# Mamba mixer: the per-token B coefficients that the Vector engine's scale step reads are moved into spare columns of the identity's PSUM bank

A Trainium2 kernel in raw Bass, reviewed for correctness before it was run.

## The reference

~~~python
import numpy as np
import jax
import jax.numpy as jnp
def _softmax(x, axis=-1):
    return jax.nn.softmax(x, axis=axis)
def _gelu(x):
    return jax.nn.gelu(x, approximate=True)
def _silu(x):
    return jax.nn.silu(x)
def _sigmoid(x):
    return jax.nn.sigmoid(x)
def _layernorm(x, axis=-1, eps=1e-05):
    m = jnp.mean(x, axis=axis, keepdims=True)
    v = jnp.var(x, axis=axis, keepdims=True)
    return (x - m) / jnp.sqrt(v + eps)
def _scatter_add(tgt, idx, src, axis=0):
    return tgt.at[idx].add(src)
def _segment_sum(src, seg, n):
    return jax.ops.segment_sum(src, seg, n)
kernel_name = 'mk_hybrid_d1_jaxref_r4_85708f'
def setup_inputs(seed: int=0):
    np.random.seed(seed)
    _w = jnp.asarray
    def _L0_attn_a_setup():
        import jax, jax.numpy as jnp
        import numpy as np
        import math
        B, S, D = (2, 1024, 256)
        key = jax.random.key(seed)
        ks = jax.random.split(key, 8)
        s = 1.0 / math.sqrt(D)
        return {'x': jax.random.normal(ks[0], (B, S, D), dtype=jnp.float32), 'Wq': jax.random.normal(ks[1], (D, D), dtype=jnp.float32) * s, 'bq': jax.random.normal(ks[2], (D,), dtype=jnp.float32) * s, 'Wk': jax.random.normal(ks[3], (D, D), dtype=jnp.float32) * s, 'bk': jax.random.normal(ks[4], (D,), dtype=jnp.float32) * s, 'Wv': jax.random.normal(ks[5], (D, D), dtype=jnp.float32) * s, 'bv': jax.random.normal(ks[6], (D,), dtype=jnp.float32) * s, 'phase_bias': jnp.zeros((D,), dtype=jnp.float32)}
    _L0_attn_a_in = _L0_attn_a_setup()
    def _L0_attn_b_setup():
        import jax, jax.numpy as jnp
        import numpy as np
        from jax import lax
        B_, L, DM = (2, 512, 256)
        DI, N, K, R = (512, 16, 4, 64)
        EPS = 1e-05
        def _rmsnorm(x, w, eps=EPS):
            var = jnp.mean(x * x, axis=-1, keepdims=True)
            return x * lax.rsqrt(var + eps) * w
        def _causal_depthwise_conv(u, conv_w, conv_b):
            lhs = jnp.transpose(u, (0, 2, 1))
            lhs = jnp.pad(lhs, ((0, 0), (0, 0), (K - 1, 0)))
            rhs = conv_w[:, None, :]
            out = lax.conv_general_dilated(lhs, rhs, window_strides=(1,), padding='VALID', dimension_numbers=('NCH', 'OIH', 'NCH'), feature_group_count=DI)
            return jnp.transpose(out, (0, 2, 1)) + conv_b
        def _mamba_mixer(h, in_proj_w, conv_w, conv_b, x_proj_w, dt_proj_w, dt_proj_b, A_log, D, out_proj_w):
            xz = h @ in_proj_w
            u, z = jnp.split(xz, 2, axis=-1)
            u = jax.nn.silu(_causal_depthwise_conv(u, conv_w, conv_b))
            xdbl = u @ x_proj_w
            dt_r = xdbl[..., :R]
            Bm = xdbl[..., R:R + N]
            Cm = xdbl[..., R + N:]
            dt = jax.nn.softplus(dt_r @ dt_proj_w + dt_proj_b)
            A = -jnp.exp(A_log)
            def step(hst, inp):
                dt_t, B_t, C_t, u_t = inp
                dA = jnp.exp(dt_t[..., None] * A)
                dBu = dt_t[..., None] * B_t[:, None, :] * u_t[..., None]
                hst = dA * hst + dBu
                y = jnp.einsum('bdn,bn->bd', hst, C_t)
                return (hst, y)
            xs = (jnp.swapaxes(dt, 0, 1), jnp.swapaxes(Bm, 0, 1), jnp.swapaxes(Cm, 0, 1), jnp.swapaxes(u, 0, 1))
            h0 = jnp.zeros((u.shape[0], DI, N), dtype=u.dtype)
            _, ys = lax.scan(step, h0, xs)
            y = jnp.swapaxes(ys, 0, 1) + u * D
            y = y * jax.nn.silu(z)
            return y @ out_proj_w
        key = jax.random.key(seed)
        ks = jax.random.split(key, 12)
        w = lambda k, s: jax.random.normal(k, s, dtype=jnp.float32) * 0.02
        inp = {'x': jax.random.normal(ks[0], (B_, L, DM), dtype=jnp.float32), 'hormone_vectors': jax.random.normal(ks[1], (B_, 64), dtype=jnp.float32), 'norm_w': jnp.ones((DM,), dtype=jnp.float32), 'in_proj_w': w(ks[2], (DM, 2 * DI)), 'conv_w': w(ks[3], (DI, K)), 'conv_b': jnp.zeros((DI,), dtype=jnp.float32), 'x_proj_w': w(ks[4], (DI, R + 2 * N)), 'dt_proj_w': w(ks[5], (R, DI)), 'dt_proj_b': jax.random.uniform(ks[6], (DI,), dtype=jnp.float32, minval=-4.0, maxval=-2.0), 'A_log': jnp.log(jnp.broadcast_to(jnp.arange(1, N + 1, dtype=jnp.float32), (DI, N))), 'D': jnp.ones((DI,), dtype=jnp.float32), 'out_proj_w': w(ks[7], (DI, DM))}
        return inp
    _L0_attn_b_in = _L0_attn_b_setup()
    def _L0_ffn_setup():
        import jax, jax.numpy as jnp
        import numpy as np
        SL, BS, HS = (512, 4, 256)
        FF = 1024
        E, RANK, TOPK = (8, 64, 2)
        key = jax.random.key(seed)
        ks = jax.random.split(key, 7)
        s = 0.02
        return {'x': jax.random.normal(ks[0], (SL, BS, HS), jnp.float32), 'expert_weights': jax.random.uniform(ks[1], (SL * BS, TOPK), jnp.float32), 'expert_indices': jax.random.randint(ks[2], (SL * BS, TOPK), 0, E).astype(jnp.int32), 'w1_A': jax.random.normal(ks[3], (E * RANK, HS), jnp.float32) * s, 'w1_B': jax.random.normal(ks[4], (E * RANK, FF), jnp.float32) * s, 'w2_A': jax.random.normal(ks[5], (E * RANK, FF), jnp.float32) * s, 'w2_B': jax.random.normal(ks[6], (E * RANK, HS), jnp.float32) * s}
    _L0_ffn_in = _L0_ffn_setup()
    _d = {'L0_attn_a_x': _L0_attn_a_in['x'], 'L0_attn_a_Wq': _L0_attn_a_in['Wq'], 'L0_attn_a_bq': _L0_attn_a_in['bq'], 'L0_attn_a_Wk': _L0_attn_a_in['Wk'], 'L0_attn_a_bk': _L0_attn_a_in['bk'], 'L0_attn_a_Wv': _L0_attn_a_in['Wv'], 'L0_attn_a_bv': _L0_attn_a_in['bv'], 'L0_attn_a_phase_bias': _L0_attn_a_in['phase_bias'], 'L0_attn_b_hormone_vectors': _L0_attn_b_in['hormone_vectors'], 'L0_attn_b_norm_w': _L0_attn_b_in['norm_w'], 'L0_attn_b_in_proj_w': _L0_attn_b_in['in_proj_w'], 'L0_attn_b_conv_w': _L0_attn_b_in['conv_w'], 'L0_attn_b_conv_b': _L0_attn_b_in['conv_b'], 'L0_attn_b_x_proj_w': _L0_attn_b_in['x_proj_w'], 'L0_attn_b_dt_proj_w': _L0_attn_b_in['dt_proj_w'], 'L0_attn_b_dt_proj_b': _L0_attn_b_in['dt_proj_b'], 'L0_attn_b_A_log': _L0_attn_b_in['A_log'], 'L0_attn_b_D': _L0_attn_b_in['D'], 'L0_attn_b_out_proj_w': _L0_attn_b_in['out_proj_w'], 'L0_ffn_expert_weights': _L0_ffn_in['expert_weights'], 'L0_ffn_expert_indices': _L0_ffn_in['expert_indices'], 'L0_ffn_w1_A': _L0_ffn_in['w1_A'], 'L0_ffn_w1_B': _L0_ffn_in['w1_B'], 'L0_ffn_w2_A': _L0_ffn_in['w2_A'], 'L0_ffn_w2_B': _L0_ffn_in['w2_B']}
    _x0 = _d['L0_attn_a_x']
    _d['L0_attn_a_x'] = jax.random.normal(jax.random.fold_in(jax.random.key(seed), 1), (16, 512, 256), dtype=_x0.dtype)
    del _x0
    return _d
def reference(L0_attn_a_x, L0_attn_a_Wq, L0_attn_a_bq, L0_attn_a_Wk, L0_attn_a_bk, L0_attn_a_Wv, L0_attn_a_bv, L0_attn_a_phase_bias, L0_attn_b_hormone_vectors, L0_attn_b_norm_w, L0_attn_b_in_proj_w, L0_attn_b_conv_w, L0_attn_b_conv_b, L0_attn_b_x_proj_w, L0_attn_b_dt_proj_w, L0_attn_b_dt_proj_b, L0_attn_b_A_log, L0_attn_b_D, L0_attn_b_out_proj_w, L0_ffn_expert_weights, L0_ffn_expert_indices, L0_ffn_w1_A, L0_ffn_w1_B, L0_ffn_w2_A, L0_ffn_w2_B):
    def _L0_attn_a_ref(x, Wq, bq, Wk, bk, Wv, bv, phase_bias):
        import jax, jax.numpy as jnp
        import numpy as np
        import math
        B, S, D = (2, 1024, 256)
        d = x.shape[-1]
        wavelengths = jnp.arange(1, d + 1, dtype=jnp.float32) * (2.0 * math.pi / d)
        inv_wl = 1.0 / (wavelengths + 1e-08)
        Q = jnp.einsum('bsd,ed->bse', x, Wq) + bq
        K = jnp.einsum('bsd,ed->bse', x, Wk) + bk
        V = jnp.einsum('bsd,ed->bse', x, Wv) + bv
        theta_q = Q * inv_wl + phase_bias
        theta_k = K * inv_wl + phase_bias
        sim = jnp.einsum('bsd,btd->bst', jnp.cos(theta_q), jnp.cos(theta_k)) + jnp.einsum('bsd,btd->bst', jnp.sin(theta_q), jnp.sin(theta_k))
        weights = jax.nn.softmax(sim / math.sqrt(d), axis=-1)
        return jnp.einsum('bst,btd->bsd', weights, V)
    def _L0_attn_b_ref(x, hormone_vectors, norm_w, in_proj_w, conv_w, conv_b, x_proj_w, dt_proj_w, dt_proj_b, A_log, D, out_proj_w):
        import jax, jax.numpy as jnp
        import numpy as np
        from jax import lax
        B_, L, DM = (2, 512, 256)
        DI, N, K, R = (512, 16, 4, 64)
        EPS = 1e-05
        def _rmsnorm(x, w, eps=EPS):
            var = jnp.mean(x * x, axis=-1, keepdims=True)
            return x * lax.rsqrt(var + eps) * w
        def _causal_depthwise_conv(u, conv_w, conv_b):
            lhs = jnp.transpose(u, (0, 2, 1))
            lhs = jnp.pad(lhs, ((0, 0), (0, 0), (K - 1, 0)))
            rhs = conv_w[:, None, :]
            out = lax.conv_general_dilated(lhs, rhs, window_strides=(1,), padding='VALID', dimension_numbers=('NCH', 'OIH', 'NCH'), feature_group_count=DI)
            return jnp.transpose(out, (0, 2, 1)) + conv_b
        def _mamba_mixer(h, in_proj_w, conv_w, conv_b, x_proj_w, dt_proj_w, dt_proj_b, A_log, D, out_proj_w):
            xz = h @ in_proj_w
            u, z = jnp.split(xz, 2, axis=-1)
            u = jax.nn.silu(_causal_depthwise_conv(u, conv_w, conv_b))
            xdbl = u @ x_proj_w
            dt_r = xdbl[..., :R]
            Bm = xdbl[..., R:R + N]
            Cm = xdbl[..., R + N:]
            dt = jax.nn.softplus(dt_r @ dt_proj_w + dt_proj_b)
            A = -jnp.exp(A_log)
            def step(hst, inp):
                dt_t, B_t, C_t, u_t = inp
                dA = jnp.exp(dt_t[..., None] * A)
                dBu = dt_t[..., None] * B_t[:, None, :] * u_t[..., None]
                hst = dA * hst + dBu
                y = jnp.einsum('bdn,bn->bd', hst, C_t)
                return (hst, y)
            xs = (jnp.swapaxes(dt, 0, 1), jnp.swapaxes(Bm, 0, 1), jnp.swapaxes(Cm, 0, 1), jnp.swapaxes(u, 0, 1))
            h0 = jnp.zeros((u.shape[0], DI, N), dtype=u.dtype)
            _, ys = lax.scan(step, h0, xs)
            y = jnp.swapaxes(ys, 0, 1) + u * D
            y = y * jax.nn.silu(z)
            return y @ out_proj_w
        del hormone_vectors
        h = _rmsnorm(x, norm_w)
        return x + _mamba_mixer(h, in_proj_w, conv_w, conv_b, x_proj_w, dt_proj_w, dt_proj_b, A_log, D, out_proj_w)
    def _L0_ffn_ref(x, expert_weights, expert_indices, w1_A, w1_B, w2_A, w2_B):
        import jax, jax.numpy as jnp
        import numpy as np
        SL, BS, HS = (512, 4, 256)
        FF = 1024
        E, RANK, TOPK = (8, 64, 2)
        sl, bs, hs = x.shape
        T = sl * bs
        top_k = expert_indices.shape[-1]
        flat_e = expert_indices.reshape(-1)
        flat_w = expert_weights.reshape(-1)
        order = jnp.argsort(flat_e, stable=True)
        bin_ids = flat_e[order]
        tok = order // top_k
        xr = x.reshape(T, hs)[tok]
        w1A = w1_A.reshape(E, RANK, hs)
        w1B = w1_B.reshape(E, RANK, FF)
        w2A = w2_A.reshape(E, RANK, FF)
        w2B = w2_B.reshape(E, RANK, hs)
        out = jnp.zeros_like(xr)
        for e in range(E):
            mask = (bin_ids == e).astype(xr.dtype)[:, None]
            h = jax.nn.gelu(xr @ w1A[e].T @ w1B[e], approximate=False)
            ye = h @ w2A[e].T @ w2B[e]
            out = out + mask * ye
        y = jnp.zeros((T, hs), xr.dtype).at[tok].add(flat_w[order][:, None] * out)
        return y.reshape(sl, bs, hs)
    x = L0_attn_a_x
    x = x + _L0_attn_a_ref(_layernorm(x, axis=-1), L0_attn_a_Wq, L0_attn_a_bq, L0_attn_a_Wk, L0_attn_a_bk, L0_attn_a_Wv, L0_attn_a_bv, L0_attn_a_phase_bias)
    x = x + _L0_ffn_ref(_layernorm(x, axis=-1), L0_ffn_expert_weights, L0_ffn_expert_indices, L0_ffn_w1_A, L0_ffn_w1_B, L0_ffn_w2_A, L0_ffn_w2_B)
    x = x + _L0_attn_b_ref(_layernorm(x, axis=-1), L0_attn_b_hormone_vectors, L0_attn_b_norm_w, L0_attn_b_in_proj_w, L0_attn_b_conv_w, L0_attn_b_conv_b, L0_attn_b_x_proj_w, L0_attn_b_dt_proj_w, L0_attn_b_dt_proj_b, L0_attn_b_A_log, L0_attn_b_D, L0_attn_b_out_proj_w)
    x = x + _L0_ffn_ref(_layernorm(x, axis=-1), L0_ffn_expert_weights, L0_ffn_expert_indices, L0_ffn_w1_A, L0_ffn_w1_B, L0_ffn_w2_A, L0_ffn_w2_B)
    return x
_drawn_inputs = setup_inputs
def setup_inputs(seed=0):
    import zlib
    import numpy as np
    out = dict(_drawn_inputs(seed))
    spreads = {'L0_attn_a_phase_bias': (0.0, 2.0),
     'L0_attn_b_norm_w': (1.0, 0.6),
     'L0_attn_b_conv_b': (0.0, 0.8),
     'L0_attn_b_D': (1.0, 0.6)}
    factors = {'L0_attn_a_Wq': 3.324,
     'L0_attn_a_bq': 31.794,
     'L0_attn_a_Wk': 3.159,
     'L0_attn_a_bk': 34.061,
     'L0_attn_b_in_proj_w': 8.0,
     'L0_attn_b_conv_w': 8.0,
     'L0_attn_b_x_proj_w': 8.0,
     'L0_attn_b_dt_proj_w': 8.0,
     'L0_attn_b_dt_proj_b': 8.0,
     'L0_attn_b_A_log': 8.0,
     'L0_attn_b_out_proj_w': 8.0,
     'L0_ffn_expert_weights': 8.0,
     'L0_ffn_w1_A': 8.0,
     'L0_ffn_w1_B': 8.0,
     'L0_ffn_w2_A': 8.0,
     'L0_ffn_w2_B': 8.0}
    for name, (base, spread) in spreads.items():
        noise = np.random.default_rng([zlib.crc32(name.encode()), seed]).standard_normal(out[name].shape)
        drawn = base * np.exp(spread * noise) if base else spread * noise
        out[name] = jnp.asarray(drawn.astype(out[name].dtype))
    for name, factor in factors.items():
        out[name] = (out[name] * factor).astype(out[name].dtype)
    return out
~~~

## The kernel before

This version passed the check below.

Parts that the change does not touch are left out, as marked.

~~~python
import concourse.bass as bass
from concourse import mybir
from contextlib import ExitStack
import math
import numpy as np
F32 = mybir.dt.float32
I32 = mybir.dt.int32
F32R = mybir.dt.float32r
ALU = mybir.AluOpType
ACT = mybir.ActivationFunctionType
P = 128
EPS = 1e-5
class Step:
    def __init__(self, base, j, items):
        self.base, self.j, self.items = base, j, items
    def has(self, o):
        return not isinstance(self.base, int) or 0 <= 2 * self.base + self.j + o < self.items
    def reuses(self, o):
        return not isinstance(self.base, int) or 2 * self.base + self.j + o >= 2
    def item(self, o):
        return 2 * self.base + (self.j + o)
    def half(self, o):
# ... lines 23 to 34 left out
def attention(nc, x, wqkT, wvT, bqk, bv, phase, inv_wl, ident, x1):
    NB, S, D = x.shape
    TT, KT = S // P, D // P
    NF = 2 * KT
    MAGIC = 1.5 * 2.0 ** 23
    C1 = 6.28125
    C2 = 2.0 * math.pi - C1
    PI_IN = 3.1415925
    with ExitStack() as ctx:
        def sb(name, shape, dt=F32):
            return ctx.enter_context(nc.sbuf_tensor("a_" + name, shape, dt))
        def sem(name):
            return ctx.enter_context(nc.semaphore("a_" + name))
# ... lines 48 to 79 left out
        ps_t = [ctx.enter_context(nc.psum_tensor(f"a_ps_t{r}", [P, 512], F32)) for r in range(2)]
        ring = [ctx.enter_context(nc.psum_tensor(f"a_ring{r}", [P, 512], F32)) for r in range(2)]
        ps_s = [ctx.enter_context(nc.psum_tensor(f"a_ps_s{r}", [P, 512], F32)) for r in range(2)]
        ps_o = [ctx.enter_context(nc.psum_tensor(f"a_ps_o{r}", [P, 512], F32)) for r in range(2)]
# ... lines 84 to 114 left out
        def _(sp):
            sp.dma_start(id_sb[:, :], ident).then_inc(w_loaded, 16)
            sp.dma_start(w_raw[:, :, 0:2 * D], wqkT.rearrange("(k p) e -> p k e", p=P)).then_inc(w_loaded, 16)
            sp.dma_start(w_raw[:, :, 2 * D:3 * D], wvT.rearrange("(k p) e -> p k e", p=P)).then_inc(w_loaded, 16)
            sp.dma_start(b_v[:, :], bv.to_broadcast([P, D])).then_inc(w_loaded, 16)
            sp.dma_start(bqk_c[:, :], bqk).then_inc(w_loaded, 16)
            sp.dma_start(wl_c[:, :], inv_wl).then_inc(w_loaded, 16)
# ... lines 122 to 156 left out
        def _(dve):
# ... lines 158 to 168 left out
            def emit(st):
# ... lines 170 to 175 left out
                if st.has(1):
# ... lines 177 to 179 left out
                    for v in range(2):
                        dve.wait_ge(ring_full[v], 3 * b + 3)
                        nc.vector.tensor_tensor(vals[h][:, 2 * v:2 * v + 2, 0:D],
                                                ring[v][:, :].rearrange("p (t d) -> p t d", d=D),
                                                b_v[:, :].unsqueeze(1).to_broadcast([P, 2, D]),
                                                ALU.add).then_inc(ring_free[v], 1)
                    for r in range(2):
# ... lines 187 to 253 left out
        def _(act):
            act.wait_ge(shift_set, 5)
            def emit(st):
# ... lines 257 to 273 left out
                if st.has(1):
# ... lines 275 to 284 left out
                    nc.scalar.activation(trig[:, NF:2 * NF, :], cos_in[:, :, :], ACT.Sin, bias=half_pi[:, 0:1],
                                         scale=-1.0).then_inc(trig_in_used, 1)
                    nc.scalar.activation(trig_hi[h][:, 0:NF, :], trig[:, 0:NF, :], ACT.Copy)\
                        .then_inc(trig_high, 1)
                    act.wait_ge(trig_in_used, 3 * b + 3)
                    nc.scalar.activation(trig_hi[h][:, NF:2 * NF, :], trig[:, NF:2 * NF, :], ACT.Copy)\
                        .then_inc(trig_high, 1)
            run_steps(act, emit, NB, 3)
# ... lines 293 to 358 left out
AXIS = mybir.AxisListType
ROUTE = {}
def expert_ffn(nc, tag, x, weights, indices, experts, w1aT, w1b, w2aT, w2b, ident):
    D = x.shape[2]
    TOK, TOPK = weights.shape
    ER, FF = w1b.shape
    E = experts.shape[1]
    R = ER // E
    TS = 256
    HS = TS // P
    NT, KT, FT = TOK // P, D // P, FF // P
    NC = TOPK * NT
    MT = (TOK * TOPK + E * (TS - 1)) // TS
    NH = MT * HS
    QF = FT // 2
    MAGIC = 1.5 * 2.0 ** 23
    XR = 4
    YG = 4
    xf = x.rearrange("b s d -> (b s) d")
    first = "slots" not in ROUTE
    if first:
        ROUTE["slots"] = nc.dram_tensor("r_slots", [P, NH], I32, kind="Internal").ap()
        ROUTE["places"] = nc.dram_tensor("r_places", [P, NC], I32, kind="Internal").ap()
        ROUTE["owner"] = nc.dram_tensor("r_owner", [1, MT], I32, kind="Internal").ap()
    held = []
    y_rows = nc.dram_tensor(tag + "y_rows", [MT * TS, D], F32, kind="Internal").ap()
    with ExitStack() as ctx:
        def sb(name, shape, dt=F32):
            return ctx.enter_context(nc.sbuf_tensor(tag + name, shape, dt))
        def sem(name):
            held.append(nc.alloc_semaphore(tag + name))
            return held[-1]
        def psum(name, shape):
            return ctx.enter_context(nc.psum_tensor(tag + name, shape, F32))
# ... lines 393 to 438 left out
        if first:
            with ExitStack() as one:
                r_step, r_pairs, r_list, r_stored = (sem(n) for n in ("r_step", "r_pairs", "r_list", "r_stored"))
                def rt(name, shape, dt=F32):
                    return one.enter_context(nc.sbuf_tensor(tag + "r_" + name, shape, dt))
# ... lines 444 to 478 left out
                def _(dve):
# ... lines 480 to 489 left out
                    for k in range(TOPK):
                        nc.vector.tensor_tensor(hit[:, k, :, :], ex_sb[:, :].unsqueeze(1).to_broadcast([P, NT, E]),
                                                g_f[:, :, k:k + 1].to_broadcast([P, NT, E]),
                                                ALU.is_equal).then_inc(r_step, 1)
                    dve.wait_ge(r_step, 8)
# ... lines 495 to 524 left out
                    nc.vector.tensor_tensor(place_e[:, :, :], place_e[:, :, :],
                                            base[:, :].unsqueeze(1).to_broadcast([P, NC, E]),
                                            ALU.add).then_inc(r_step, 1)
                    dve.wait_ge(r_step, 20)
# ... lines 529 to 534 left out
                    nc.vector.scalar_tensor_tensor(out=token[:, :], in0=run[:, 0:NT], scalar=float(P),
                                                   in1=ps_t[:, 0, 0:1].to_broadcast([P, NT]), op0=ALU.mult,
                                                   op1=ALU.add).then_inc(r_step, 1)
                    dve.wait_ge(r_step, 22)
# ... lines 539 to 546 left out
                    nc.vector.scalar_tensor_tensor(out=row_lo[:, :], in0=row_hi[:, :], scalar=-float(P),
                                                   in1=place[:, :], op0=ALU.mult, op1=ALU.add).then_inc(r_step, 1)
                    nc.vector.tensor_tensor(is_hi[:, :, :], run[:, 0:NH].unsqueeze(1).to_broadcast([P, NC, NH]),
                                            row_hi[:, :].unsqueeze(2).to_broadcast([P, NC, NH]),
                                            ALU.is_equal).then_inc(r_step, 1)
                    dve.wait_ge(r_step, 28)
                    nc.vector.tensor_tensor(is_lo[:, :, :], run[:, :].unsqueeze(1).to_broadcast([P, NC, P]),
                                            row_lo[:, :].unsqueeze(2).to_broadcast([P, NC, P]),
                                            ALU.is_equal).then_inc(r_step, 1)
                    for k in range(TOPK):
                        part = is_hi[:, k * NT:(k + 1) * NT, :]
                        nc.vector.tensor_tensor(part, part, token[:, :].unsqueeze(2).to_broadcast([P, NT, NH]),
                                                ALU.mult).then_inc(r_step, 1)
                    nc.vector.tensor_tensor(passed[:, :, :], ends[:, :].unsqueeze(1).to_broadcast([P, MT, E]),
                                            run[:, 0:MT].unsqueeze(2).to_broadcast([P, MT, E]),
                                            ALU.is_le).then_inc(r_step, 1)
                    dve.wait_ge(r_step, 32)
# ... lines 564 to 751 left out
        def _(act):
            def high(j):
                act.wait_ge(a_full, j + 1)
                if j >= 2:
                    act.wait_ge(up_done, 2 * j - 2)
                nc.scalar.activation(a_split[j % 2][:, :], ps_a[:, j % 2, :], ACT.Copy).then_inc(a_high, 1)
            def bend(j, q):
                act.wait_ge(up_done, 2 * j + q + 1)
# ... lines 760 to 762 left out
            def y_out(j):
                act.wait_ge(y_full, j + 1)
                if j >= 2:
                    act.wait_ge(y_stored[j % 2], 16 * (j // 2))
                nc.scalar.activation(y_sb[j % 2][:, :, :], ps_y[:, :, :], ACT.Copy).then_inc(y_ready, 1)
            def split(j):
                e = act.value_load(owner[0:1, j:j + 1], min_val=0, max_val=E - 1)
                if j >= 2:
                    act.wait_ge(up_done, 2 * j - 2)
                nc.scalar.activation(s_hi[j % 2][:, :], w_1b[:, bass.ds(e, 1), :].rearrange("p a f -> p (a f)"),
                                     ACT.Copy).then_inc(s_high, 1)
            if not first:
                act.wait_ge(r_loaded, 64)
# ... lines 776 to 867 left out
def mamba(nc, x_in, out, w_in, conv_w, conv_b, norm_w, w_x, w_dt, b_dt, a_log, d_skip, w_out,
          pick_bc, sum_n, ident):
    NB, S, D = x_in.shape
    DI = w_out.shape[0]
    K = conv_w.shape[2]
    R = w_dt.shape[0]
    RX = w_x.shape[1]
    N = (RX - R) // 2
    TT, KT, CT = S // P, D // P, DI // P
    CH, Q = 32, P // 32
    G = N // Q
    NP = N // 2
    UN = CT * NP
    PAD = K - 1
    RING = 4
    SR = 2
    TURNS = {
# ... lines 885 to 909 left out
    BANK = {(kind, k): n % 2 for n, (kind, k, _) in enumerate(order)}
    BEFORE = {(kind, k): order[n - 2] if n >= 2 else (*order[n - 2][:2], order[n - 2][2] - 1)
              for n, (kind, k, _) in enumerate(order)}
    assert len(order) % 2 == 0
    with ExitStack() as ctx:
        def sb(name, shape, dt=F32):
            return ctx.enter_context(nc.sbuf_tensor("m_" + name, shape, dt))
        def sem(name):
            return ctx.enter_context(nc.semaphore("m_" + name))
        def psum(name, shape):
            return ctx.enter_context(nc.psum_tensor("m_" + name, shape, F32))
        win = sb("win", [P, KT, 2 * DI])
        wx = sb("wx", [P, CT, RX])
        wdt = sb("wdt", [RX + 1, DI])
        wout = sb("wout", [P, CT, D])
        cw = sb("cw", [P, CT, K])
        cb = sb("cb", [P, CT])
        tap = sb("tap", [P, CT, K, P])
        nw = sb("nw", [P, KT])
        dsk = sb("dsk", [P, CT])
        aneg = sb("aneg", [P, CT, N])
        id_sb = sb("ident", [P, P])
        neg_half = sb("neg_half", [P, TT])
        minus = sb("minus", [P, TT])
        eps = sb("eps", [P, TT])
        xin = sb("xin", [P, TT, D])
        xw = sb("xw", [P, TT, D])
        stats = sb("stats", [P, TT, 6])
        mv = sb("mv", [P, TT, 2])
        rstd = sb("rstd", [P, TT])
        rrms = sb("rrms", [P, TT])
        res_scale = sb("res_scale", [P, TT])
        res_shift = sb("res_shift", [P, TT])
        h_scale = sb("h_scale", [P, TT])
        h_shift = sb("h_shift", [P, TT])
        hT = sb("hT", [P, KT, S])
        up = sb("up", [P, 2, PAD + S])
        xd = sb("xd", [RX + 1, S])
        bt = [sb(f"bt{h}", [P, N, TT]) for h in range(2)]
        sp_a = sb("sp_a", [P, S])
        sp_e = sb("sp_e", [P, S])
        sp_l = sb("sp_l", [P, S])
        dt_sb = sb("dt", [P, CT, S])
        du_sb = sb("du", [P, 2, S])
        duT = sb("duT", [P, CT, TT, P])
        u_sb = [sb(f"u{h}", [P, CT, S]) for h in range(2)]
        z_sb = [sb(f"z{h}", [P, CT, S]) for h in range(2)]
        bdiag = sb("bdiag", [P, NP // 2, 2 * TT, P])
        duB = sb("duB", [P, SR, 2, TT, P])
        c_all = sb("c_all", [P, NP, 2, S])
        decay = sb("decay", [P, RING, 2, S])
        state = sb("state", [P, RING, 2, S])
        y_sb = sb("y", [P, TT, P])
        ps_d = [psum(f"ps_d{r}", [P, 2, S]) for r in range(2)]
        ps_y = psum("ps_y", [P, TT, P])
        ps_i = psum("ps_i", [P, S])
        ps_f = [psum(f"ps_f{r}", [P, S]) for r in range(2)]
        c_rows = nc.dram_tensor("m_c_rows", [N, S], F32, kind="Internal").ap()
        w_loaded = sem("w_loaded")
        set_up = sem("set_up")
        consts_set = sem("consts_set")
        a_ready = sem("a_ready")
        a_neg = sem("a_neg")
        id_ready = sem("id_ready")
        xin_loaded = sem("xin_loaded")
        mv_done = sem("mv_done")
        norm_step = sem("norm_step")
        norm_ready = sem("norm_ready")
        res_made = sem("res_made")
        res_stored = sem("res_stored")
        xh_ready = sem("xh_ready")
        t_full, hT_ready = sem("t_full"), sem("hT_ready")
        u_full, up_ready = sem("u_full"), sem("up_ready")
        v_full, u_ready = sem("v_full"), sem("u_ready")
        z_full, z_ready = sem("z_full"), sem("z_ready")
        x_full, xd_ready = sem("x_full"), sem("xd_ready")
        b_full, bt_ready = sem("b_full"), sem("bt_ready")
        dt_full, dt_part = sem("dt_full"), sem("dt_part")
        du_full, duT_ready = sem("du_full"), sem("duT_ready")
        y_full, gated = sem("y_full"), sem("gated")
        o_full, o_added = sem("o_full"), sem("o_added")
        skipped = sem("skipped")
        sp_abs, sp_exp, sp_sum, sp_log, sp_back = (sem(n) for n in ("sp_abs", "sp_exp", "sp_sum", "sp_log", "sp_back"))
        sp_fix, dt_ready = sem("sp_fix"), sem("dt_ready")
        du_ready = sem("du_ready")
        c_stored = sem("c_stored")
        c_loaded = [sem(f"c_loaded{n}") for n in range(NP)]
        b_ready = sem("b_ready")
        scaled = sem("scaled")
        decay_ready = sem("decay_ready")
        drive_full = sem("drive_full")
        scanned = sem("scanned")
        weighed = sem("weighed")
        summed = sem("summed")
        y_out = sem("y_out")
        res_back = sem("res_back")
        stored = sem("stored")
        NW = 12 + DI // CH
        OVER = {"T": (hT_ready, KT), "U": (up_ready, CT), "V": (u_ready, CT), "Z": (z_ready, CT),
                "X": (xd_ready, 1), "B": (bt_ready, 1), "DT": (dt_part, CT), "DU": (duT_ready, CT),
                "Y": (gated, CT), "O": (o_added, 2)}
        def rows(t, b):
            return t[bass.ds(b, 1), :, :].rearrange("a (t p) d -> p (a t) d", p=P)
        def f_bank(kind, k):
            return ps_f[BANK[kind, k]]
        block = ctx.enter_context(nc.Block())
        @block.sync
        def _(sp):
            for dst, src in ((id_sb[:, :], ident), (win[:, :, :], w_in.rearrange("(k p) e -> p k e", p=P)),
                             (wx[:, :, :], w_x.rearrange("(k p) e -> p k e", p=P)),
                             (wdt[0:R, :], w_dt), (wout[:, :, :], w_out.rearrange("(k p) e -> p k e", p=P)),
                             (cw[:, :, :], conv_w), (cb[:, :], conv_b), (nw[:, :], norm_w),
                             (dsk[:, :], d_skip)):
                sp.dma_start(dst, src).then_inc(w_loaded, 16)
            for c in range(CT):
                sp.dma_start(wdt[RX:RX + 1, c * P:(c + 1) * P], b_dt[:, c:c + 1].rearrange("p c -> c p"),
                             allow_slow_non_contiguous=True).then_inc(w_loaded, 16)
            for blk in range(DI // CH):
                p0 = CH * (blk % Q)
                for q in range(Q):
                    sp.dma_start(aneg[p0:p0 + CH, blk // Q, G * q:G * q + G],
                                 a_log[:, blk, :].rearrange("(c q) g -> c q g", q=Q)[:, q, :]).then_inc(w_loaded, 16)
            def count(v):
                return v if isinstance(v, int) else sp.snap(v)
            def c_pair(st, o, n):
                b = st.item(o)
# ... lines 1036 to 1133 left out
            run_steps(pool, emit, NB, 2, 1)
        @block.vector
        def _(dve):
            dve.wait_ge(w_loaded, 16 * (9 + CT + Q * (DI // CH)))
            nc.vector.memset(neg_half[:, :], -0.5).then_inc(consts_set, 1)
            nc.vector.memset(minus[:, :], -1.0).then_inc(consts_set, 1)
            nc.vector.memset(eps[:, :], EPS).then_inc(consts_set, 1)
            nc.vector.memset(wdt[R:RX, :], 0.0).then_inc(set_up, 1)
            nc.vector.memset(xd[RX:RX + 1, :], 1.0).then_inc(set_up, 1)
            nc.vector.memset(up[:, :, 0:PAD], 0.0).then_inc(set_up, 1)
            nc.vector.memset(decay[:, :, :, 0:1], 0.0).then_inc(set_up, 1)
            for c in range(CT):
                for k in range(K):
                    nc.vector.tensor_scalar(tap[:, c, k, :], id_sb[:, :], cw[:, c, k:k + 1], None,
                                            ALU.mult).then_inc(set_up, 1)
            nc.vector.tensor_copy(ps_i[:, 0:P], id_sb[:, :]).then_inc(id_ready, 1)
            dve.wait_ge(id_ready, 1)
            dve.wait_ge(a_ready, 1)
            nc.vector.tensor_scalar(aneg[:, :, :], aneg[:, :, :], -1.0, None, ALU.mult).then_inc(a_neg, 1)
            def dt_relu(st, o, k):
                b = st.item(o)
                n = CT * b + k
                dve.wait_ge(sp_exp, n + 1)
                if st.has(o - 1):
                    dve.wait_ge(decay_ready, UN * b - UN + NP * (k + 1))
                nc.vector.scalar_tensor_tensor(out=dt_sb[:, k, :], in0=f_bank("DT", k)[:, :], scalar=0.0,
                                               in1=sp_e[:, :], op0=ALU.max, op1=ALU.add).then_inc(dt_part, 1)
            def y_read(st, o, c):
                b = st.item(o)
                dve.wait_ge(summed, UN * b + NP * (c + 1))
                if c or st.has(o - 1):
                    dve.wait_ge(y_full, CT * b + c)
                nc.vector.tensor_copy(y_sb[:, :, :], ps_y[:, :, :]).then_inc(y_out, 1)
            def gate(st, o, c):
                h, b = st.half(o), st.item(o)
                n = CT * b + c
                f = f_bank("Y", c)
                dve.wait_ge(y_full, n + 1)
                nc.vector.scalar_tensor_tensor(out=f[:, :], in0=u_sb[h][:, c, :], scalar=dsk[:, c:c + 1],
                                               in1=f[:, :], op0=ALU.mult, op1=ALU.add).then_inc(skipped, 1)
                dve.wait_ge(skipped, n + 1)
                dve.wait_ge(z_ready, n + 1)
                nc.vector.tensor_tensor(z_sb[h][:, c, :], f[:, :], z_sb[h][:, c, :], ALU.mult).then_inc(gated, 1)
            def scale(st, o, i):
                h, b = st.half(o), st.item(o)
                c, n, r = i // NP, i % NP, i // 2 % SR
                if n == 0:
                    dve.wait_ge(duT_ready, CT * b + c + 1)
                if i == 0:
                    dve.wait_ge(bt_ready, b + 1)
                if i >= 2 * SR or st.has(o - 1):
                    dve.wait_ge(drive_full, UN * b + i - 2 * SR + 1)
                nc.vector.tensor_tensor(duB[:, r, :, :, :], duT[:, c, :, :].unsqueeze(1).to_broadcast([P, 2, TT, P]),
                                        bt[h][:, 2 * n:2 * n + 2, :].unsqueeze(3).to_broadcast([P, 2, TT, P]),
                                        ALU.mult).then_inc(scaled, 1)
            def diagonal(st, o, n):
                h, b = st.half(o), st.item(o)
                dve.wait_ge(bt_ready, b + 1)
                if st.has(o - 1):
                    dve.wait_ge(drive_full, UN * b - NP + n + 1)
                nc.vector.tensor_tensor(bdiag[:, n // 2, :, :], ps_i[:, 0:P].unsqueeze(1).to_broadcast([P, 2 * TT, P]),
                                        bt[h][:, 2 * n:2 * n + 2, :].rearrange("p n t -> p (n t)").unsqueeze(2)
                                        .to_broadcast([P, 2 * TT, P]), ALU.mult).then_inc(b_ready, 1)
            def emit(st):
                for i in range(UN):
                    if st.has(0):
                        g = UN * st.item(0) + i
                        r = i % RING
                        dve.wait_ge(decay_ready, g + 1)
                        dve.wait_ge(drive_full, g + 1)
                        if i >= RING or st.has(-1):
                            dve.wait_ge(summed, g - RING + 1)
                        nc.vector.tensor_tensor_scan(state[:, r, :, :].rearrange("p n t -> p (n t)"),
                                                     decay[:, r, :, :].rearrange("p n t -> p (n t)"),
                                                     ps_d[i % 2][:, :, :].rearrange("p n t -> p (n t)"), 0.0,
                                                     ALU.mult, ALU.add).then_inc(scanned, 1)
                    if i % 2 and i + 3 < UN and st.has(0):
                        scale(st, 0, i + 3)
                    if i % 2 and i + 3 >= UN and st.has(1):
                        scale(st, 1, i + 3 - UN)
                    if i == 1 and st.has(-1):
                        y_read(st, -1, 3)
                    if i in (9, 17, 25) and st.has(0):
                        y_read(st, 0, (i - 9) // 8)
                    if i == 0 and st.has(0):
                        diagonal(st, 0, NP - 1)
                    if i == 2 and st.has(0):
                        dt_relu(st, 0, 3)
                    if i == 4 and st.has(-1):
                        gate(st, -1, 3)
                    if i in (6, 7) and st.has(-1):
                        b, v = st.item(-1), i - 6
                        dve.wait_ge(res_back, 16 * (b + 1))
                        dve.wait_ge(o_full, 2 * b + v + 1)
                        nc.vector.tensor_tensor(xw[:, 2 * v:2 * v + 2, :], xw[:, 2 * v:2 * v + 2, :],
                                                f_bank("O", v)[:, :].rearrange("p (t d) -> p t d", d=D),
                                                ALU.add).then_inc(o_added, 1)
                    if i in (12, 20, 28) and st.has(0):
                        gate(st, 0, (i - 12) // 8)
                    if i == 14 and st.has(2):
                        b = st.item(2)
                        dve.wait_ge(xin_loaded, 16 * (b + 1))
                        if st.has(1):
                            dve.wait_ge(norm_ready, 4 * b)
                        for t in range(TT):
                            nc.vector.bn_stats(stats[:, t, :], xin[:, t, :])
                        dve.drain()
                        for t in range(TT):
                            ins = nc.vector.bn_aggr(mv[:, t, :], stats[:, t, :])
                        ins.then_inc(mv_done, 1)
                    if i in (17, 20, 24) and st.has(1):
                        dt_relu(st, 1, (17, 20, 24).index(i))
                    if i in (26, 28, 30) and st.has(1):
                        diagonal(st, 1, i - 25)
            run_steps(dve, emit, NB, 2, 1)
        @block.scalar
        def _(act):
            act.wait_ge(w_loaded, 16 * (9 + CT + Q * (DI // CH)))
            nc.scalar.preload_act_table_set("exp_and_others")
            nc.scalar.activation(aneg[:, :, :], aneg[:, :, :], ACT.Exp).then_inc(a_ready, 1)
            act.wait_ge(a_neg, 1)
            act.wait_ge(set_up, 4)
            def decays(st, o, i):
                b = st.item(o)
                c, r = i // NP, i % RING
                if i % NP == 0:
                    act.wait_ge(dt_ready, CT * b + c + 1)
                if i >= RING or st.has(o - 1):
                    act.wait_ge(scanned, UN * b + i - RING + 1)
                for j in range(2):
                    n = 2 * (i % NP) + j
                    ins = nc.scalar.activation(decay[:, r, j, 1:S], dt_sb[:, c, 1:S], ACT.Exp,
                                               scale=aneg[:, c, n:n + 1])
                ins.then_inc(decay_ready, 1)
            def softplus(st, o, k):
                b = st.item(o)
                n = CT * b + k
                f = f_bank("DT", k)
                act.wait_ge(dt_full, n + 1)
                if k or st.has(o - 1):
                    act.wait_ge(dt_ready, n)
                nc.scalar.activation(sp_a[:, :], f[:, :], ACT.Abs).then_inc(sp_abs, 1)
                act.wait_ge(sp_abs, n + 1)
                nc.scalar.activation(sp_e[:, :], sp_a[:, :], ACT.Exp, scale=-1.0).then_inc(sp_exp, 1)
                act.wait_ge(sp_exp, n + 1)
                nc.scalar.activation(sp_a[:, :], sp_e[:, :], ACT.Identity, bias=1.0).then_inc(sp_sum, 1)
                act.wait_ge(sp_sum, n + 1)
                nc.scalar.activation(sp_l[:, :], sp_a[:, :], ACT.Ln).then_inc(sp_log, 1)
                nc.scalar.preload_act_table_set("exp_and_others")
                nc.scalar.activation(sp_a[:, :], sp_a[:, :], ACT.Identity, bias=-1.0).then_inc(sp_back, 1)
            def to_duT(st, o, c):
                b = st.item(o)
                act.wait_ge(du_full, CT * b + c + 1)
                if st.has(o - 1):
                    act.wait_ge(drive_full, UN * b - UN + NP * (c + 1))
                nc.scalar.activation(duT[:, c, :, :].rearrange("p t d -> p (t d)"), f_bank("DU", c)[:, :],
                                     ACT.Copy).then_inc(duT_ready, 1)
            def silu(st, dst, kind, full, done, pair):
                h, b = st.half(1), st.item(1)
                for c in pair:
                    act.wait_ge(full, CT * b + c + 1)
                    if st.reuses(1) and kind == "V":
# ... lines 1296 to 1299 left out
                    nc.scalar.activation(dst[h][:, c, :], f_bank(kind, c)[:, :], ACT.Silu,
                                         bias=bias).then_inc(done, 1)
                nc.scalar.preload_act_table_set("exp_and_others")
            def emit(st):
                for i in range(UN):
                    if i < UN - 2 and st.has(0):
                        decays(st, 0, i + 2)
                    if i >= UN - 2 and st.has(1):
                        decays(st, 1, i + 2 - UN)
                    if i == 0 and st.has(1):
                        h, b = st.half(1), st.item(1)
                        for k in range(KT):
                            act.wait_ge(t_full, KT * b + k + 1)
                            if k == 0 and st.has(0):
                                act.wait_ge(z_full, CT * b)
                            nc.scalar.activation(hT[:, k, :], f_bank("T", k)[:, :], ACT.Copy,
                                                 scale=nw[:, k:k + 1]).then_inc(hT_ready, 1)
                    if i == 1 and st.has(0):
                        softplus(st, 0, 3)
                    if i in (1, 2, 5, 6) and st.has(1):
                        b, c = st.item(1), (1, 2, 5, 6).index(i)
                        act.wait_ge(u_full, CT * b + c + 1)
                        if c >= 2:
                            act.wait_ge(v_full, CT * b + c - 1)
                        elif st.has(0):
                            act.wait_ge(v_full, CT * (b - 1) + c + 3)
                        nc.scalar.activation(up[:, c % 2, PAD:PAD + S], f_bank("U", c)[:, :],
                                             ACT.Copy).then_inc(up_ready, 1)
                    if i in (4, 8) and st.has(1):
                        silu(st, u_sb, "V", v_full, u_ready, (0, 1) if i == 4 else (2, 3))
                    if i in (10, 13) and st.has(1):
                        silu(st, z_sb, "Z", z_full, z_ready, (0, 1) if i == 10 else (2, 3))
                    if i == 6 and st.has(0):
                        to_duT(st, 0, 3)
                    if i == 11 and st.has(1):
                        b = st.item(1)
                        act.wait_ge(x_full, b + 1)
                        if st.has(0):
                            act.wait_ge(c_stored, 16 * Q * b)
                            act.wait_ge(weighed, UN * b - UN + NP)
                            act.wait_ge(dt_full, CT * b)
                        nc.scalar.activation(xd[0:RX, :], f_bank("X", 0)[0:RX, :], ACT.Copy).then_inc(xd_ready, 1)
                    if i == 14 and st.has(1):
                        b = st.item(1)
                        act.wait_ge(b_full, b + 1)
                        if st.reuses(1):
                            act.wait_ge(b_ready, NP // 2 * (b - 1))
                            act.wait_ge(scaled, UN // 2 * (b - 1))
                        f = f_bank("B", 0)[:, 0:TT * RX].rearrange("p (t r) -> p r t", r=RX)[:, R:R + N, :]
                        nc.scalar.activation(bt[st.half(1)][:, :, :].rearrange("p (q g) t -> p q g t", q=Q),
                                             f.rearrange("p (g q) t -> p q g t", q=Q), ACT.Copy).then_inc(bt_ready, 1)
                    if i in (16, 19, 23) and st.has(1):
                        softplus(st, 1, (16, 19, 23).index(i))
                    if i in (21, 25, 29) and st.has(1):
                        to_duT(st, 1, (i - 21) // 4)
                    if i == 17 and st.has(2):
                        b = st.item(2)
                        act.wait_ge(norm_ready, 4 * (b + 1))
                        if st.has(-1):
                            act.wait_ge(stored, 16 * (b - 2))
                        if st.has(1):
                            act.wait_ge(res_stored, 16 * b)
                        for t in range(TT):
                            ins = nc.scalar.activation(xw[:, t, :], xin[:, t, :], ACT.Identity,
                                                       scale=res_scale[:, t:t + 1], bias=res_shift[:, t:t + 1])
                        ins.then_inc(res_made, 1)
                    if i == 19 and st.has(2):
                        for t in range(TT):
                            nc.scalar.activation(xin[:, t, :], xin[:, t, :], ACT.Identity,
                                                 scale=h_scale[:, t:t + 1], bias=h_shift[:, t:t + 1])\
                                .then_inc(xh_ready, 1)
            run_steps(act, emit, NB, 2, 1)
        @block.tensor
        def _(pe):
            pe.wait_ge(w_loaded, 16 * (9 + CT + Q * (DI // CH)))
            pe.wait_ge(set_up, 4 + CT * K)
            def take(st, kind, k):
                before, j, o = BEFORE[kind, k]
                if st.has(o):
                    over, per = OVER[before]
                    pe.wait_ge(over, per * st.item(o) + j + 1)
                return f_bank(kind, k)
            def project_in(st, o, kind, c, e, full):
                f = take(st, kind, c)
                pe.wait_ge(hT_ready, KT * (st.item(o) + 1))
                for k in range(KT):
                    ins = nc.tensor.matmul(f[:, :], win[:, k, e * P:(e + 1) * P], hT[:, k, :],
                                           start=(k == 0), stop=(k == KT - 1))
                ins.then_inc(full, 1)
            def turn(st, kind, k, o):
                if not st.has(o):
                    return
                h, b = st.half(o), st.item(o)
                if kind == "U":
                    project_in(st, o, "U", k, k, u_full)
                if kind == "Z":
                    project_in(st, o, "Z", k, CT + k, z_full)
                if kind == "T":
                    f = take(st, kind, k)
                    pe.wait_ge(xh_ready, TT * (b + 1))
# ... lines 1400 to 1416 left out
                if kind == "B":
                    f = take(st, kind, k)
                    pe.wait_ge(xd_ready, b + 1)
                    for t in range(TT):
                        ins = nc.tensor.transpose(f[:, t * RX:(t + 1) * RX], xd[0:RX, t * P:(t + 1) * P],
                                                  id_sb[0:RX, 0:RX])
                    ins.then_inc(b_full, 1)
                if kind == "DT":
                    f = take(st, kind, k)
# ... lines 1426 to 1499 left out
def kernel(**inputs):
# ... lines 1501 to 1503 left out
    NB, S, D = x.shape
# ... lines 1505 to 1509 left out
    DI, N = m["A_log"].shape
    R, CH, E = m["dt_proj_w"].shape[0], 32, 8
    Q = P // CH
    G = N // Q
# ... lines 1514 to 1517 left out
    lay = {
# ... lines 1519 to 1526 left out
        "experts": np.tile(np.arange(E, dtype=np.float32), (P, 1)),
# ... lines 1528 to 1548 left out
    for name, v in lay.items():
        arrays[name] = np.ascontiguousarray(v)
        ap[name] = nc.dram_tensor(name, v.shape, mybir.dt.from_np(v.dtype), kind="ExternalInput").ap()
    out = nc.dram_tensor("out", x.shape, F32, kind="ExternalOutput").ap()
    x1 = nc.dram_tensor("x1", x.shape, F32, kind="Internal").ap()
# ... lines 1554 to 1563 left out
~~~

## The change

The scale step multiplies `duT` by broadcast B coefficients and used to read both operands from SBUF, so its second input came through the SBUF read interface that VectorE shares with GpSimd. The change keeps a copy of each item's B coefficients in unused columns of the PSUM bank that already holds the identity, one 64-column area per item parity. VectorE makes that copy once per item at unit 25 and signals `bt_put`. `scale` then reads one SBUF operand and one PSUM operand, while `diagonal` keeps reading `bt` from SBUF.

~~~diff
--- before.py
+++ after.py
@@ -963,8 +963,9 @@
         ps_d = [psum(f"ps_d{r}", [P, 2, S]) for r in range(2)]
         ps_y = psum("ps_y", [P, TT, P])
         ps_i = psum("ps_i", [P, S])
         ps_f = [psum(f"ps_f{r}", [P, S]) for r in range(2)]
+        ps_bt = [ps_i[:, P + h * N * TT:P + (h + 1) * N * TT].rearrange("p (n t) -> p n t", t=TT) for h in range(2)]
         c_rows = nc.dram_tensor("m_c_rows", [N, S], F32, kind="Internal").ap()
         w_loaded = sem("w_loaded")
         set_up = sem("set_up")
         consts_set = sem("consts_set")
@@ -982,9 +983,9 @@
         u_full, up_ready = sem("u_full"), sem("up_ready")
         v_full, u_ready = sem("v_full"), sem("u_ready")
         z_full, z_ready = sem("z_full"), sem("z_ready")
         x_full, xd_ready = sem("x_full"), sem("xd_ready")
-        b_full, bt_ready = sem("b_full"), sem("bt_ready")
+        b_full, bt_ready, bt_put = sem("b_full"), sem("bt_ready"), sem("bt_put")
         dt_full, dt_part = sem("dt_full"), sem("dt_part")
         du_full, duT_ready = sem("du_full"), sem("duT_ready")
         y_full, gated = sem("y_full"), sem("gated")
         o_full, o_added = sem("o_full"), sem("o_added")
@@ -1179,13 +1180,13 @@
                 c, n, r = i // NP, i % NP, i // 2 % SR
                 if n == 0:
                     dve.wait_ge(duT_ready, CT * b + c + 1)
                 if i == 0:
-                    dve.wait_ge(bt_ready, b + 1)
+                    dve.wait_ge(bt_put, b + 1)
                 if i >= 2 * SR or st.has(o - 1):
                     dve.wait_ge(drive_full, UN * b + i - 2 * SR + 1)
                 nc.vector.tensor_tensor(duB[:, r, :, :, :], duT[:, c, :, :].unsqueeze(1).to_broadcast([P, 2, TT, P]),
-                                        bt[h][:, 2 * n:2 * n + 2, :].unsqueeze(3).to_broadcast([P, 2, TT, P]),
+                                        ps_bt[h][:, 2 * n:2 * n + 2, :].unsqueeze(3).to_broadcast([P, 2, TT, P]),
                                         ALU.mult).then_inc(scaled, 1)
             def diagonal(st, o, n):
                 h, b = st.half(o), st.item(o)
                 dve.wait_ge(bt_ready, b + 1)
@@ -1242,8 +1243,11 @@
                             ins = nc.vector.bn_aggr(mv[:, t, :], stats[:, t, :])
                         ins.then_inc(mv_done, 1)
                     if i in (17, 20, 24) and st.has(1):
                         dt_relu(st, 1, (17, 20, 24).index(i))
+                    if i == 25 and st.has(1):
+                        dve.wait_ge(bt_ready, st.item(1) + 1)
+                        nc.vector.tensor_copy(ps_bt[st.half(1)], bt[st.half(1)][:, :, :]).then_inc(bt_put, 1)
                     if i in (26, 28, 30) and st.has(1):
                         diagonal(st, 1, i - 25)
             run_steps(dve, emit, NB, 2, 1)
         @block.scalar
@@ -1345,10 +1349,11 @@
                         if st.reuses(1):
                             act.wait_ge(b_ready, NP // 2 * (b - 1))
                             act.wait_ge(scaled, UN // 2 * (b - 1))
                         f = f_bank("B", 0)[:, 0:TT * RX].rearrange("p (t r) -> p r t", r=RX)[:, R:R + N, :]
-                        nc.scalar.activation(bt[st.half(1)][:, :, :].rearrange("p (q g) t -> p q g t", q=Q),
-                                             f.rearrange("p (g q) t -> p q g t", q=Q), ACT.Copy).then_inc(bt_ready, 1)
+                        f = f.rearrange("p (g q) t -> p q g t", q=Q)
+                        nc.scalar.activation(bt[st.half(1)][:, :, :].rearrange("p (q g) t -> p q g t", q=Q), f,
+                                             ACT.Copy).then_inc(bt_ready, 1)
                     if i in (16, 19, 23) and st.has(1):
                         softplus(st, 1, (16, 19, 23).index(i))
                     if i in (21, 25, 29) and st.has(1):
                         to_duT(st, 1, (i - 21) // 4)
~~~

## The check

The check is the build for the chip, then a run in the instruction-level simulator with its race detector on. The run must end, and the outputs must be finite and agree with the reference within bounds. The ways it can end:

A. it passes
B. a data race: two accesses to the same memory (SBUF, PSUM or DRAM) that nothing orders, a PSUM bank conflict among them
C. a semaphore race: a wait that different increments can meet, or an increment or clear that is not ordered with a wait and can change what the wait sees
D. deadlock or hang: instructions wait on each other for ever, whether the build finds the cycle, the simulator stops, or the run times out
E. NaN or inf turns up in an output or on the way
F. wrong values: finite, but they differ from the reference by more than the check allows
G. a read of memory that was never written or still holds another tile's data, or an access out of bounds
H. the build refuses the kernel: no space, an operand or instruction that the hardware rules do not allow, or a check of the builder such as low-precision accumulation
I. the chip stops the program with an error

## The review, before the run

Sizes are S=512, P=128, N=16, TT=4, NP=8, CT=4, UN=32 and NB=16.

**Space and layout.** `ps_i` is one bank of 512 fp32 columns, and the identity uses 0:128. `ps_bt[0]` is 128:192 and `ps_bt[1]` is 192:256, so they overlap neither each other nor the identity. The eight banks are still 4 (`ps_d`) + 1 + 1 + 2. The copy goes from `[P, 16, 4]` to `[P, 16, 4]` in the same n, t order, fp32 to fp32, so values are exact. The ACT edit only moves a `rearrange` onto its own line.

**Operand rules.** `scale` now has one PSUM input and one SBUF input. The Trainium skill's PSUM page allows VectorE one PSUM tensor input and 4-byte writes to PSUM, and both hold. The `[2, TT, P]` broadcast has the same shape and strides as before. `diagonal` already reads `ps_i` with a zero step. `f_bank("B", 0)[...].rearrange(...)[:, R:R + N, :]` already slices a rearranged access pattern.

**Bank conflict.** In the code shown, only VectorE touches `ps_i`: the identity copy, `diagonal`, the new copy and `scale`. PE outputs go to `f_bank`, and the `ps_d` and `ps_y` banks are separate. Some PE and Pool lines are not shown, but Pool cannot reach PSUM and a PE write here would already have threatened the identity.

**Copy to scale (RAW).** `scale(st, 1, 0)` runs at i=29, after the copy at i=25 of the same step. It waits `dve.wait_ge(bt_put, b + 1)`. There is one increment per item, under the same `st.has(1)`, and only this copy increments the semaphore. Item 0 is copied in the prologue step where item(1)=0, so nothing unwritten is read. Later scales of the item follow that wait in the same queue.

**Reuse of `ps_bt[h]` (WAR).** Item b overwrites what the scales of item b-2 read. The copy waits `bt_ready >= b+1`. ACT's write of `bt` for item b first waited `scaled >= UN // 2 * (b - 1)`, which is 16(b-1), all scales through item b-2. The `drive_full` waits before the scans give the same order again. During the copy, scales of item b-1 are still being issued, but they read the other parity's columns.

**Reuse of `bt[h]`.** Its readers are now the copy and four diagonals. ACT's next write waits `b_ready >= 4*(b-1)` for the diagonals. Its `scaled` wait covers the copy as well, because the first scale of item b-2 is issued only after VectorE saw `bt_put`. No separate ACT wait on `bt_put` is needed.

**Copy's own input.** `dve.wait_ge(bt_ready, st.item(1) + 1)` orders ACT's write of `bt` before the read. `diagonal` keeps its own `bt_ready` wait.

**Deadlock.** The new wait at i=25 comes four units before the old one in `scale`. At i=17 VectorE already waits, in `dt_relu`, on `sp_exp` for the same item. ACT's softplus at i=16 produces that, after its `bt` write at i=14 in the same queue. The new wait therefore adds no edge that did not already exist by i=17. Nothing on ACT, PE or Pool waits for `bt_put`.

**Parity.** The copy uses `st.half(1)`. The next step's scales use `st.half(0)` for the same item, and ACT writes `bt[st.half(1)]`. These agree in the unrolled and the dynamic steps.

**Semaphores.** There is one more, about 62 in this function, against the 256 on the core, of which some are reserved.

The place that deserves the least trust is the WAR on `ps_bt[h]`, since it has no direct wait. It is closed by the chain scaled → ACT → `bt_ready`.

Chances: A 92%, B 3%, C 1%, D 1%, E 0.5%, F 1%, G 0.5%, H 1%, I 0%.

Forecast: A

## The result

The version passed the check. It also gave the right result on a Trainium2 chip.

## An earlier try

An earlier version of this change failed with a data race:

~~~text
PsumBankConflict: PSUM bank conflict (core 0): Activation WRITE(m_ps_i) and the earlier DVE READ(m_ps_i) both use PSUM bank 5, partitions 0-31, and nothing orders them: the earlier instruction is DVE instruction #943 and engine Activation is only synchronized with DVE instructions through #931. Two engines may not access one 2048-byte PSUM bank within the same 32-partition quadrant at the same time, reads included and whether or not their bytes overlap (here partitions 0-127 on DVE and 0-127 on Activation): the bank is one single-ported RAM per partition and the hardware does not arbitrate. On trn2 the NEFF runs to completion and NRT reports TRAINIUM_NC_ERROR_TYPE_PSUM_COLLISION (NRT_EXEC_COMPLETED_WITH_ERR, code 1004), a colliding read can return corrupted data and a colliding Activation or DVE write is mostly dropped; measured for every pairing of a PE write, an Activation read or write and a DVE read or write in one block, clean across quadrants and across banks. Order the two with a semaphore wait, or put them on different banks. (neuron-cc's scheduler fences such pairs, in a pass concourse does not run; Tile serializes the accesses to each PSUM bank.)
[cut]
~~~

From that version to this one:

~~~diff
--- before.py
+++ after.py
@@ -1001,19 +1001,19 @@
         drive_full = sem("drive_full")
         scanned = sem("scanned")
         weighed = sem("weighed")
         summed = sem("summed")
         y_out = sem("y_out")
         res_back = sem("res_back")
         stored = sem("stored")
         NW = 12 + DI // CH
         OVER = {"T": (hT_ready, KT), "U": (up_ready, CT), "V": (u_ready, CT), "Z": (z_ready, CT),
-                "X": (xd_ready, 1), "B": (bt_put, 1), "DT": (dt_part, CT), "DU": (duT_ready, CT),
+                "X": (xd_ready, 1), "B": (bt_ready, 1), "DT": (dt_part, CT), "DU": (duT_ready, CT),
                 "Y": (gated, CT), "O": (o_added, 2)}
         def rows(t, b):
             return t[bass.ds(b, 1), :, :].rearrange("a (t p) d -> p (a t) d", p=P)
         def f_bank(kind, k):
             return ps_f[BANK[kind, k]]
         block = ctx.enter_context(nc.Block())
         @block.sync
         def _(sp):
             for dst, src in ((id_sb[:, :], ident), (win[:, :, :], w_in.rearrange("(k p) e -> p k e", p=P)),
@@ -1238,18 +1238,21 @@
                             dve.wait_ge(norm_ready, 4 * b)
                         for t in range(TT):
                             nc.vector.bn_stats(stats[:, t, :], xin[:, t, :])
                         dve.drain()
                         for t in range(TT):
                             ins = nc.vector.bn_aggr(mv[:, t, :], stats[:, t, :])
                         ins.then_inc(mv_done, 1)
                     if i in (17, 20, 24) and st.has(1):
                         dt_relu(st, 1, (17, 20, 24).index(i))
+                    if i == 25 and st.has(1):
+                        dve.wait_ge(bt_ready, st.item(1) + 1)
+                        nc.vector.tensor_copy(ps_bt[st.half(1)], bt[st.half(1)][:, :, :]).then_inc(bt_put, 1)
                     if i in (26, 28, 30) and st.has(1):
                         diagonal(st, 1, i - 25)
             run_steps(dve, emit, NB, 2, 1)
         @block.scalar
         def _(act):
             act.wait_ge(w_loaded, 16 * (9 + CT + Q * (DI // CH)))
             nc.scalar.preload_act_table_set("exp_and_others")
             nc.scalar.activation(aneg[:, :, :], aneg[:, :, :], ACT.Exp).then_inc(a_ready, 1)
             act.wait_ge(a_neg, 1)
@@ -1344,20 +1347,18 @@
                         b = st.item(1)
                         act.wait_ge(b_full, b + 1)
                         if st.reuses(1):
                             act.wait_ge(b_ready, NP // 2 * (b - 1))
                             act.wait_ge(scaled, UN // 2 * (b - 1))
                         f = f_bank("B", 0)[:, 0:TT * RX].rearrange("p (t r) -> p r t", r=RX)[:, R:R + N, :]
                         f = f.rearrange("p (g q) t -> p q g t", q=Q)
                         nc.scalar.activation(bt[st.half(1)][:, :, :].rearrange("p (q g) t -> p q g t", q=Q), f,
                                              ACT.Copy).then_inc(bt_ready, 1)
-                        nc.scalar.activation(ps_bt[st.half(1)].rearrange("p (q g) t -> p q g t", q=Q), f,
-                                             ACT.Copy).then_inc(bt_put, 1)
                     if i in (16, 19, 23) and st.has(1):
                         softplus(st, 1, (16, 19, 23).index(i))
                     if i in (21, 25, 29) and st.has(1):
                         to_duT(st, 1, (i - 21) // 4)
                     if i == 17 and st.has(2):
                         b = st.item(2)
                         act.wait_ge(norm_ready, 4 * (b + 1))
                         if st.has(-1):
                             act.wait_ge(stored, 16 * (b - 2))
~~~

## Which parts matter

Each of these was run through the same check:

- the change without its part at lines 1183 to 1183 (from `dve.wait_ge(bt_ready, b + 1)`) of the kernel before: failed with a data race ("RaceCondition: Single-core race (core 0) / READ(m_ps_i) without proper synchronization with prior op WRITE(m_ps_i) which is DVE instruction #902, but this READ is only synchronized with DVE instructions through #900. / Prior Instruction I-7927 : DVE TensorCopy wait:S[m_bt_ready]>=1 out=[dt.float32@m_ps_i_set+128:[[512, 128], [1, 64]]] in=[dt.float32@m_bt0_set:[[64, 128], [1, 64]]]  update:S[m_bt_put]++1")
- the change without its part at lines 1246 to 1246 (from `if i in (26, 28, 30) and st.has(1):`) of the kernel before: deadlocked ("DeadlockException: Deadlock detected! / simulate(): machine quiescent with 43 timeline(s) still parked — deadlock: /   core 0 I-11184: parked on DeviceAcquire { device: Engine { engine: PE, component: WAIT_STAGE }, role: OTHER, parts: DeviceParts { mask: 65535, mode: 0 } }")

## Why

**One engine owns the bank.** In the lines printed, every access to `ps_i` is VectorE's: the identity `tensor_copy`, `diagonal`, the new copy and `scale`. Placing B in columns 128:256 of that bank therefore needs no ordering between engines while VectorE does the placing; a write by another engine would have to be ordered against every VectorE access to the bank.

The earlier try decides this. There ScalarE wrote `ps_bt` directly at unit 14. It failed with `PsumBankConflict`: an Activation write and an earlier VectorE read on bank 5, "reads included and whether or not their bytes overlap". ScalarE's reuse waits at that point, made only under `st.reuses(1)`, are `b_ready >= NP // 2 * (b - 1)` and `scaled >= UN // 2 * (b - 1)`. Those cover items through b-2, while `scale` for item b-1 may still be reading the bank. Disjoint columns do not help, because the bank and its 32-partition quadrants are what collide. In the passing version ScalarE's step at unit 14 writes `bt`, in SBUF, and not `ps_bt`.

**Copy before the first read.** The copy ends in `.then_inc(bt_put, 1)`, and `scale` waits `dve.wait_ge(bt_put, b + 1)` when i == 0. Both are on VectorE, yet program order was not enough. With `bt_ready` left in that wait, the detector reported `READ(m_ps_i)` against a `TensorCopy` that waits on `S[m_bt_ready]>=1` and writes at `m_ps_i_set+128`. That is item 0, in parity area 0. The read was synchronized only through #900 and the write was #902. The Trainium skill's VectorE page says that the DRAIN does not make a same-engine read after a write safe, and that AWS's compiler treats one as needing a semaphore. The stale reads measured there went away with one VectorE instruction in between, and here the diagonals at units 26 and 28 lie in between, so the run shows the detector's rule and not a stale value.

**Counts.** For every item, `emit` passes i == 25 once under `st.has(1)`, so `bt_put` reaches b+1 by item b's copy. The first `scale` of that item is called at i == 29 of the same step. Without the copy nothing increments `bt_put`. VectorE, which issues the scans and all the scales, then stops at that wait, and the run deadlocked. The message names a parked PE timeline; that this follows from VectorE's stop is inferred.

**Reuse of `ps_bt[h]`.** Item b overwrites what item b-2's scales read. The copy waits `bt_ready >= st.item(1) + 1`, and ScalarE wrote `bt` only after `scaled` reached 16(b-1). There are 16 scales per item, since i takes even values only, so all scales through item b-2 are covered.

**Reuse of `bt[h]`.** ScalarE never waits on `bt_put`. Its `scaled` wait covers the copy, because item b-2's scales begin only after `bt_put` reached b-1. Its `b_ready` wait covers the diagonals.

**Release of the B bank.** `OVER["B"]` names `bt_ready`, and ScalarE's copy into `bt` is the only read of `f_bank("B", 0)` printed. The earlier try named `bt_put` there. Keeping that name with the late VectorE copy would never release the bank: PE's turn for DT 1 at unit 18 would wait in `take` for `bt_put`, and VectorE cannot pass `dt_relu` at unit 20 to reach the copy without that turn; this was not run.

**Numbers.** The copy is fp32 to fp32 in the same n, t order, so the product is unchanged.

The runs do not test the two reuse chains one by one. Removing the copy's own `bt_ready` wait alone was not run, nor was a copy at another unit. No timing is shown.

## On a chip

This version gave the right result on a Trainium2 chip, so for these inputs the chip agrees with the simulator's pass. Whether `scale` now contends less with GpSimd is open: the Trainium skill's SBUF page says a second SBUF input is what contends with GpSimd's reads, but no timing is shown.

## The review in hindsight

The forecast was right. The step that decided it was "In the code shown, only VectorE touches `ps_i`", checked at the level of the bank and not of the columns. The earlier try broke exactly that condition. The review also tied the copy to the reader through `bt_put`, and the run with that wait left as `bt_ready` raced there.

One weighting was not put to the test. The review put least trust in the WAR on `ps_bt[h]`, which has no direct wait. The runs show failures elsewhere: at the read after the copy, at bank ownership, and when nothing increments `bt_put`. The review closed all three, but did not say that two instructions in VectorE's own queue still need the semaphore, which is why the `bt_put` wait could not have stayed `bt_ready`.

## What to carry to other kernels

When data is put into spare columns of a PSUM bank already in use, list every engine that touches the bank, reads included; disjoint columns do not keep two engines apart. Handing the write to the engine that already owns the bank removes the conflict between engines, but that engine's later read still needs a wait that can be met only after the write has completed, or an explicit drain between the two. When a reader is moved from a buffer to its copy, the wait on the buffer's semaphore is no longer enough: the reader needs a wait that can be met only after the copy has completed, here on the copy's semaphore (or, on the copy's own engine, an explicit drain between the two), and the increments behind a wait must match the count that it asks for.
